# A change to a kernel

A Trainium2 kernel in raw Bass. Each change is traced through the code before it is run; then its result is given, and at the end why.

## The inputs

The reference program's inputs, by name, type and shape:

~~~text
x: float32 [50000, 128]
src: int32 [25000]
dst: int32 [25000]
L0_gnn_W1: float32 [128, 256]
L0_gnn_b1: float32 [256]
L0_gnn_W2: float32 [256, 128]
L0_gnn_b2: float32 [128]
L1_gnn_W_msg: float32 [128, 128]
L1_gnn_b_msg: float32 [128]
L1_gnn_W_att: float32 [256, 1]
L1_gnn_b_att: float32 [1]
L1_gnn_W_ih: float32 [384, 128]
L1_gnn_b_ih: float32 [384]
L1_gnn_W_hh: float32 [384, 128]
L1_gnn_b_hh: float32 [384]
L1_gnn_gamma: float32 [128]
L1_gnn_beta: float32 [128]
~~~

## The kernel

This version passes the check below. Parts that the changes do not touch are left out, as marked.

~~~python
from contextlib import ExitStack
import concourse.bass as bass
import numpy as np
from concourse import mybir
N = 50000
E = 25000
D = 128
P = 128
J = 4
GN = J * P
NG = -(-N // GN)
NP = NG * GN
NT = NG * J
TAIL = N - (NG - 1) * GN
U = 4
KEPT = 58
FREE = NG - KEPT
FIRST_COLS = 7 * J
PAIRS = 5
STEPPED = 2
OH_SLOTS = 2
ET = -(-E // P)
BATCHES = ET // (2 * PAIRS)
REST = ET // 2 - BATCHES * PAIRS
EP = ET * P
EL = EP + P
DM = D + 2
FAST_COLS = ((0, 128), (128, 192), (320, 192))
W = len(FAST_COLS)
WT = W * NG
# ... lines 31 to 36 stand in the diff
PAD_DST = 65535
SKIP = 1 << 20
SURE = 1e30
LN_EPS = 1e-5
BN_EPS = 1e-5
ALU = mybir.AluOpType
ACT = mybir.ActivationFunctionType
AX_X = mybir.AxisListType.X
F32 = mybir.dt.float32
I32 = mybir.dt.int32
F16 = mybir.dt.float16
BF16 = mybir.dt.bfloat16
class Mode:
    def __init__(self, cols, wide, spans, parts, landings):
# ... lines 51 to 53 left out
    def gathered(self, n, g):
        per_group = 16 * self.landings
        return g.dma(4, self.landings) + per_group * n * groups_of_slot(g.slot(4), 4)
def tiles_of(at, n):
    return range(at // P, -(-(at + n) // P))
SLOW = Mode([(P * j, P) for j in range(J)], P, [(0, P)] * J, [[(j, 0)] for j in range(J)], 1)
FAST = Mode(FAST_COLS, WIDE, [(at - P * tiles_of(at, n)[0], P * len(tiles_of(at, n))) for at, n in FAST_COLS],
            [[(w, P * (j - tiles_of(at, n)[0])) for w, (at, n) in enumerate(FAST_COLS) if j in tiles_of(at, n)] for j in range(J)], W)
class Group:
    def __init__(self, i, c, kept=None, unroll=U):
        self.i, self.c, self.unroll = i, c, unroll
        self.index = i * unroll + c
        self.fixed = isinstance(i, int)
        self.kept = self.index >= FREE if self.fixed else kept
    def slot(self, k):
        return self.c % k
    def done(self):
# ... lines 71 to 76 stand in the diff
        return self.i * (16 * n * (self.unroll // k)) + 16 * n * (self.c // k + 1)
    def dma_freed(self, k, n=1):
        return self.i * (16 * n * (self.unroll // k)) + 16 * n * (self.c // k)
class Turn(Group):
    def __init__(self, i, c):
        super().__init__(i, c, unroll=8)
        self.turn = self.index
        self.kept = self.turn >= 2 * FREE or c % 2 == 1 if self.fixed else c % 2 == 1
        if self.fixed and self.turn >= 2 * FREE:
            self.index = self.turn
        else:
            self.index = i * 4 + c // 2 + (FREE if self.kept else 0)
    def fetched(self):
        return Group(self.i, self.c // 2, unroll=4)
def groups_of_slot(u, k):
    return len(range(u, NG, k))
# ... lines 93 to 95 left out
def wait(eng, sem, value):
    if isinstance(value, int) and value <= 0:
        return
    eng.wait_ge(sem, value)
def in_register(eng, value):
    return value if isinstance(value, int) else eng.to_reg(value)
def run_pass(eng, step, lag, kept_only=False, unroll=U):
    def at(i, u, kept=None):
        def group_of(stage_lag):
            g = Group(i, u - stage_lag, kept, unroll)
            return None if g.fixed and not (FREE if kept_only else 0) <= g.index < NG else g
        return group_of
    first, border, last = -(-(lag + unroll) // unroll), FREE // unroll, NG // unroll
    if not kept_only:
        for t in range(first * unroll):
            step(at(t // unroll, t % unroll))
        with eng.Fori(first, border) as i:
            for u in range(unroll):
                step(at(i, u, False))
    for t in range(border * unroll, (border + first) * unroll):
        step(at(t // unroll, t % unroll))
    with eng.Fori(border + first, last) as i:
        for u in range(unroll):
            step(at(i, u, True))
    for t in range(last * unroll, NG + lag):
        step(at(t // unroll, t % unroll))
def run_turns(eng, step, lag):
    def at(i, u):
        def turn_of(stage_lag):
            t = Turn(i, u - stage_lag) if not isinstance(i, int) else Turn(*divmod(i * 8 + u - stage_lag, 8))
            return None if t.fixed and not 0 <= t.turn < NG else t
        return turn_of
    first, last = -(-(lag + 8) // 8), 2 * FREE // 8
    for t in range(first * 8):
        step(at(t // 8, t % 8))
    with eng.Fori(first, last) as i:
# ... lines 132 to 135 left out
def build_gnn(nc, x, xT, src, dst, w1, b1, w2, b2, wmsg, bmsg, watt, batt, wih, bih, whh, bhh, gamma, beta, out):
    ctx = ExitStack()
    with ctx:
        def sb(name, shape, dt=F32):
            return ctx.enter_context(nc.sbuf_tensor(name, shape, dt))
        def sem(name):
            return ctx.enter_context(nc.semaphore(name))
        def sems(name, k):
            return [sem(f"{name}{u}") for u in range(k)]
        XP = nc.dram_tensor("XP", [NG, P, J * D], F32).ap()
        G2 = nc.dram_tensor("G2", [NG, P, J * D], F32).ap()
        MT = nc.dram_tensor("MT", [NG, P, J * DM], F32).ap()
        SUM = nc.dram_tensor("SUM", [NG, P, J * D], F32).ap()
        SUMM = nc.dram_tensor("SUMM", [NG, P, J * DM], F32).ap()
        OWN = nc.dram_tensor("OWN", [NG, P, J * D], F32).ap()
# ... lines 151 to 156 stand in the diff
        g2_rows = G2.rearrange("g p (j d) -> (g p j) d", d=D)
        mt_rows = MT.rearrange("g p (j d) -> (g p j) d", d=DM)
        ad_rows = AD.rearrange("g j p -> (g j) p")
        dq_rows = DQ.rearrange("g j p -> (g j) p")
        sum_rows = SUM.rearrange("g p (j d) -> (g p j) d", d=D)
        summ_rows = SUMM.rearrange("g p (j d) -> (g p j) d", d=DM)
        def group_of_table(table, g):
            return table[bass.ds(g.index, 1)].rearrange("a p n -> (a p) n")
        def row_of_group(table, g):
            return table[bass.ds(g.index, 1)].rearrange("a j p -> a (j p)").to_broadcast([P, GN])
        bank = [ctx.enter_context(nc.psum_tensor(f"bank{b}", [P, 512], F32)) for b in range(8)]
        bank_r, bank_n, bank_z = (bank[2], bank[6]), (bank[5], bank[7]), (bank[3], bank[4])
        ident = sb("ident", [P, P])
        ones = sb("ones", [P, P])
# ... lines 171 to 178 stand in the diff
        b1_sb = sb("b1_sb", [P, 2])
        bih_sb = sb("bih_sb", [P, 3])
        bhh_sb = sb("bhh_sb", [P, 3])
        brz_sb = sb("brz_sb", [P, 2])
        gb_sb = sb("gb_sb", [P, 2])
        batt_sb = sb("batt_sb", [P, 2])
        b2_row = sb("b2_row", [P, D])
        eps_sb = sb("eps_sb", [P, 2])
        ROWI = sb("ROWI", [P, WT], I32)
        LOC = sb("LOC", [P, J * NG])
        WD = sb("WD", [P, J * NG])
        DINV = sb("DINV", [P, NT])
        DSQ = sb("DSQ", [P, NT])
        slow_i = sb("slow_i", [P, 1], I32)
        def several(name, n, shape, dt=F32):
            return [sb(f"{name}{u}", shape, dt) for u in range(n)]
        e_src = sb("e_src", [P, ET], I32)
        e_dst = sb("e_dst", [P, ET], I32)
        e_rowf = sb("e_rowf", [P, ET])
        one_src = sb("one_src", [P, 1], I32)
        one_tab = sb("one_tab", [P, 1], I32)
        one_out = sb("one_out", [P, 1], I32)
        one_f = sb("one_f", [P, 2])
        e_att = sb("e_att", [P, 2])
        def two(name, shape, dt=F32):
            return [sb(f"{name}{u}", shape, dt) for u in range(2)]
# ... lines 205 to 217 left out
        hsum = sb("hsum", [P, NG])
        hsq = sb("hsq", [P, NG])
        bn = sb("bn", [P, 8])
# ... lines 221 to 227 left out
        keep = sb("keep", [P, KEPT * GN])
        def kept(g, at=0, n=GN):
            return keep[:, bass.ds((g.index - FREE) * GN + at, n)]
# ... lines 231 to 270 left out
        step_hi = early("step_hi", [P, OH_SLOTS, 2 * STEPPED, NT + 2], BF16)
        after_lo = oh_lo[:].rearrange("p s n c b -> p (s n c b)").bitcast(F32)
        after_hi = oh_hi[:].rearrange("p s n c b -> p (s n c b)").bitcast(F32)
        win_t, win_u = (after_lo[:, at:at + W * P].rearrange("p (w e) -> p w e", w=W).bitcast(I32) for at in (0, W * P))
        win_sf, win_df, win_ok, win_loc, win_wd = (after_hi[:, at * W * P:(at + 1) * W * P].rearrange("p (w e) -> p w e", w=W)
                                                   for at in range(5))
        after_steps = step_hi[:].rearrange("p s n c -> p (s n c)").bitcast(F32)
        win_eq = after_steps[:, 0:(W + 1) * P].rearrange("p (w e) -> p w e", w=W + 1)
        first_steps.close()
        pages = [sb(f"page{u}", [P, J * DM if 2 <= u < 10 else GN]) for u in range(28)][::-1]
        def names(*counts):
            left = iter(pages)
            return [[next(left)[:, 0:GN] for _ in range(n)] for n in counts]
        s_x, s_o = names(4, 4)
        s_all = s_o + s_x
# ... lines 286 to 294 stand in the diff
        w_loaded = sem("w_loaded")
        consts = sem("consts")
        oh_ready = sem("oh_ready")
        oh_used = sem("oh_used")
        steps_ready = sem("steps_ready")
        deg_plus = sem("deg_plus")
        rooted = sem("rooted")
        coarse = sem("coarse")
        c_rows = sem("c_rows")
        starts_sb = sem("starts_sb")
        windows = sem("windows")
        windows_f = sem("windows_f")
        windows_T = sem("windows_T")
        held_steps = sem("held_steps")
# ... lines 309 to 313 left out
        block = ctx.enter_context(nc.Block())
        gen = {k: sem("q_" + k) for k in "tables clear idx colT rows rows2 msg same prod att attd new out place total".split()}
        x_in, s_st = sems("x_in", 4), sems("s_st", 4) + sems("sst_oiny", 4)
        s_done, s_half, kept_in = sem("s_done"), sem("s_half"), sem("kept_in")
        landed = sems("landed", 4)
        a_st = sems("a_st", 4)
        a_oh, a_agg, a_xbs, a_own, a_trc, a_hid, a_relu, a_out, a_gs, a_rs = (
            sem("a_" + k) for k in "oh agg xb own trc hid relu out g r".split())
        a_xin, dq_st = sems("a_xin", 2), sem("dq_st")
        own_st = sems("own_st_in", 4)
        n_in, n_yst, n_mst = own_st, sems("n_yst", 4), sems("mst_ost", 8)
        n_oh, n_agg, n_zz, n_s6, n_sd, n_dq, n_var, n_root, n_rs, n_yy, n_tr, n_trc, n_mm, n_mc, n_adt, n_ad, n_hn, n_hk = (
            sem("n_" + k) for k in "oh agg zz s6 sd dq var root rs yy tr trc mm mc adt ad hn hk".split())
        h_st, ad_st = sems("h_st", 4), sem("ad_st")
# ... lines 328 to 336 stand in the diff
        def scaled_in(g):
            return s_all[g.slot(8) if g.kept else g.slot(4)]
        def scaled_st(g):
            return s_st[g.slot(8) if g.kept else g.slot(4)]
        def scaled_freed(g):
            first = FREE + (g.slot(8) - FREE) % 8
            return g.i * 16 - 16 * (first // 8) + (ROUND if g.slot(8) < 4 else 0) if g.kept else g.dma_freed(4)
        def scaled_stored(k):
            return 16 * len(range(FREE + (k - FREE) % 8, NG, 8))
        def wait_scaled_stored(eng):
            for k in range(8):
                eng.wait_ge(s_st[k], (ROUND if k < 4 else 0) + scaled_stored(k))
        def messages_stored(k):
            return 16 * len(range(k, NG, 8))
# ... lines 351 to 439 left out
        def _(sp):
            sp.dma_start(dst_e[:], dst[0:EP].rearrange("(p k) -> p k", p=P)).then_inc(loaded, 16)
            sp.dma_start(src_e[:], src[0:EP].rearrange("(p k) -> p k", p=P)).then_inc(loaded, 16)
            for t, a in ((w1_sb, w1), (wih_sb, wih), (whh_sb, whh), (b1_sb, b1), (bih_sb, bih), (bhh_sb, bhh)):
                sp.dma_start(t[:], a).then_inc(w_loaded, 16)
            sp.dma_start(w2_sb[:], w2.rearrange("(k p) o -> p k o", k=2)).then_inc(w_loaded, 16)
# ... lines 446 to 455 left out
            with sp.Fori(0, KEPT // 2) as i:
                for u in range(2):
                    sp.dma_start(keep[:, bass.ds(i * (2 * GN) + u * GN, GN)],
                                 x[bass.ds(i * 2 + (FREE + u), 1)].rearrange("a p n -> (a p) n")).then_inc(kept_in, 16)
            def scale(group_of):
                if (g := group_of(0)) and not g.kept:
                    k = g.slot(4)
                    if not (g.fixed and g.index < 4):
                        wait(sp, s_done, g.freed(4))
                        sp.dma_start(s_x[k], group_of_table(x, g)).then_inc(x_in[k], 16)
                if g := group_of(3):
                    done, half = in_register(sp, g.done()), in_register(sp, g.done() - FREE)
                    wait(sp, s_done, done)
                    if g.kept:
                        wait(sp, s_half, half)
                    sp.dma_start(group_of_table(XP, g), scaled_in(g)).then_inc(scaled_st(g), 16)
            run_pass(sp, scale, 3, unroll=8)
# ... lines 473 to 475 left out
            def conv(group_of):
                if g := group_of(0):
                    k = g.slot(2)
                    wait(sp, a_own, g.freed(2))
                    sp.dma_start(a_xt[k], group_of_table(xT, g)).then_inc(a_xin[k], 16)
                    sp.dma_start(a_dq[k], row_of_group(DQ, g)).then_inc(a_xin[k], 16)
                if (g := group_of(0)) and not g.kept:
                    k = g.slot(4)
                    wait(sp, a_xbs, g.index if g.fixed and g.index < 4 else g.freed(4))
                    sp.dma_start(a_x[k], group_of_table(x, g)).then_inc(x_in[k], 16)
                if g := group_of(6):
                    k = g.slot(4)
                    wait(sp, a_gs, g.done())
                    sp.dma_start(group_of_table(G2, g), a_g[k]).then_inc(a_st[k], 16)
                    wait(sp, a_rs, g.done())
                    sp.dma_start(group_of_table(OWN, g), a_r[k]).then_inc(own_st[k], 16)
            def conv_stored():
                wait_all_dmas(sp, a_st)
# ... lines 494 to 496 left out
            def norm(group_of):
                if g := group_of(0):
                    k = g.slot(4)
                    wait(sp, n_zz, g.freed(4))
                    if g.fixed and g.index < 4:
                        wait(sp, n_agg, g.index)
                    sp.dma_start(n_r[k], group_of_table(OWN, g)).then_inc(n_in[k], 16)
                if g := group_of(6):
                    k = g.slot(4)
                    wait(sp, n_trc, g.done())
                    sp.dma_start(group_of_table(YT, g), n_T[k]).then_inc(n_yst[k], 16)
                if g := group_of(8):
                    k = g.slot(8)
                    wait(sp, n_mc, g.done())
                    sp.dma_start(group_of_table(MT, g), n_m[k][:]).then_inc(n_mst[k], 16)
# ... lines 512 to 517 stand in the diff
                sp.wait_ge(n_yst[k], 16)
                sp.dma_start(c_y[k], YT[k:k + 1].rearrange("a p n -> (a p) n")).then_inc(c_iny[k], 16)
            sp.wait_ge(n_ad, 1)
            whole = len(AD_CHUNKS) - 1
            sp.dma_start(ad_rows[0:whole * P, :].rearrange("(q p) c -> p q c", p=P),
# ... lines 523 to 528 stand in the diff
                wait_all_dmas(sp, h_st, 1, FREE)
            general_clear(sp, 2, SUMM, DM, stored)
            def gru(group_of):
                if g := group_of(0):
                    k = g.slot(4)
# ... lines 534 to 539 stand in the diff
                    wait(sp, c_pz, g.freed(4))
                    if not (g.fixed and g.index < 2):
                        sp.dma_start(c_y[k], group_of_table(YT, g)).then_inc(c_iny[k], 16)
                    if not g.kept:
                        wait(sp, c_t1, g.freed(4))
                        sp.dma_start(c_hn[k], group_of_table(HN, g)).then_inc(h_in[k], 16)
                if (g := group_of(7)) and not g.kept:
                    k = g.slot(4)
                    wait(sp, c_hh, g.done())
                    sp.dma_start(group_of_table(HT, g), c_h[k]).then_inc(h_st[k], 16)
            run_pass(sp, gru, 7)
            wait_all_dmas(sp, h_st, 2, FREE)
            sp.wait_ge(c_sqs, FREE)
            def final(turn_of):
                if g := turn_of(0):
                    k = g.slot(8)
                    if g.fixed and g.turn == 4:
                        sp.wait_ge(c_sgs, NG)
                    wait(sp, o_tr, g.freed(8))
                    if not g.kept:
                        sp.dma_start(o_h[k // 2], group_of_table(HT, g)).then_inc(h_in[k // 2], 16)
                    sp.dma_start(o_y[k], group_of_table(YT, g)).then_inc(o_iny[k], 16)
                if g := turn_of(14):
                    k = g.slot(8)
                    wait(sp, o_oo, g.done())
                    sp.dma_start(group_of_table(out, g), o_o[k]).then_inc(o_st[k], 16)
# ... lines 566 to 569 left out
        def _(pool):
# ... lines 571 to 573 left out
            nc.gpsimd.iota(bound_c[:, 0:1], [[0, 1]], base=FAST_COLS[0][0], channel_multiplier=GN, **exact).then_inc(consts, 1)
            nc.gpsimd.iota(bound_c[:, 1:2], [[0, 1]], base=FAST_COLS[1][0], channel_multiplier=GN, **exact).then_inc(consts, 1)
            nc.gpsimd.iota(bound_c[:, 2:3], [[0, 1]], base=FAST_COLS[2][0], channel_multiplier=GN, **exact).then_inc(consts, 1)
            nc.gpsimd.iota(bound_r[:, 0, :], [[GN, NG]], base=FAST_COLS[0][0], channel_multiplier=0, **exact).then_inc(consts, 1)
            nc.gpsimd.iota(bound_r[:, 1, :], [[GN, NG]], base=FAST_COLS[1][0], channel_multiplier=0, **exact).then_inc(consts, 1)
            nc.gpsimd.iota(bound_r[:, 2, :], [[GN, NG]], base=FAST_COLS[2][0], channel_multiplier=0, **exact).then_inc(consts, 1)
# ... lines 580 to 601 left out
            def gathers(n, rows, sums, sums_by_row, width, used_rows, stored):
                flag = pool.value_load(slow_i[0:1, 0:1], min_val=0, max_val=1)
                with pool.If(flag < 1):
                    stored()
                    for index in range(NG):
                        g = Group(index // U, index % U)
# ... lines 608 to 613 left out
                    for u in range(4):
                        pool.wait_ge(landed[u], 16 * FAST.landings * (n + 1) * groups_of_slot(u, 4))
# ... lines 616 to 618 left out
                with pool.If(flag > 0):
                    for index in range(NG):
                        g = Group(index // U, index % U)
# ... lines 622 to 625 left out
                    for u in range(4):
                        pool.wait_ge(landed[u], 16 * SLOW.landings * (n + 1) * groups_of_slot(u, 4))
            def scaled_rows_stored():
                wait_scaled_stored(pool)
            def conv_rows_stored():
                wait_all_dmas(pool, a_st)
                pool.wait_ge(a_agg, NG)
# ... lines 633 to 641 left out
            gathers(0, xp_rows, SUM, sum_rows, D, a_agg, scaled_rows_stored)
# ... lines 643 to 645 left out
            for turn in range(NG):
                g = Turn(turn // 8, turn % 8)
                if not g.kept:
# ... lines 649 to 651 left out
                nc.gpsimd.tensor_scalar(o_t[g.slot(4)], kept(g) if g.kept else h, bn[:, 5:6], bn[:, 6:7],
                                        ALU.mult, ALU.add).then_inc(o_q, 1)
        @block.scalar
        def _(act):
# ... lines 656 to 669 left out
            def scale(group_of):
                if g := group_of(0):
                    if g.fixed and g.index == 1:
                        act.wait_ge(deg_plus, 2)
                        nc.scalar.activation(root[:, FIRST_COLS:NT], deg[:, FIRST_COLS:NT], ACT.Sqrt).then_inc(rooted, 1)
                    if g.fixed and g.index == FIRST_COLS // J:
# ... lines 676 to 678 left out
                    if not g.kept:
                        wait(act, x_in[g.slot(4)], g.dma(4))
                    elif g.fixed and g.index == FREE:
# ... lines 682 to 684 left out
                    for j in range(3 if g.kept else 0, J):
                        own = slice(j * D, (j + 1) * D)
                        last = nc.scalar.activation(scaled_in(g)[:, own], kept(g, j * D, D) if g.kept else s_x[g.slot(4)][:, own],
                                                    ACT.Copy, scale=DINV[:, bass.ds(g.index * J + j, 1)])
                    last.then_inc(s_done, 1)
            run_pass(act, scale, 0, unroll=8)
            wait_scaled_stored(act)
            def conv(group_of):
# ... lines 693 to 695 left out
                    wait(act, a_hid, g.done())
                    for h, rows in enumerate((a_h0, a_h1)):
                        last = nc.scalar.activation(rows[k], bank[2 + 2 * k + h][:], ACT.Relu, bias=b1_sb[:, h:h + 1])
                    last.then_inc(a_relu, 1)
                if g := group_of(4):
                    k = g.slot(4)
                    wait(act, a_out, g.done())
                    wait(act, a_st[k], g.dma_freed(4))
                    for j in range(J):
                        own = slice(j * D, (j + 1) * D)
                        last = nc.scalar.activation(a_g[k][:, own], bank[6 + g.slot(2)][:, own], ACT.Copy,
                                                    scale=DINV[:, bass.ds(g.index * J + j, 1)])
                    last.then_inc(a_gs, 1)
            run_pass(act, conv, 4)
# ... lines 710 to 715 stand in the diff
                    nc.scalar.activation(st_q[k][:], st_v[k][:], ACT.Sqrt, bias=eps_sb[:, 0:1], scale=1.0 / D).then_inc(n_root, 1)
                if (g := group_of(3)) and not (g.fixed and g.index >= OWN_ROWS):
                    k = g.slot(4)
                    wait(act, n_rs, g.done())
                    wait(act, n_mst[g.slot(8)], g.dma_freed(8))
                    for j in range(J):
                        last = nc.scalar.activation(n_m[g.slot(8)][:, j * DM:j * DM + D], n_z[k][:, j * D:(j + 1) * D], ACT.Identity,
                                                    bias=st_m[k][:, j:j + 1], scale=st_r[k][:, j:j + 1])
                    last.then_inc(n_yy, 1)
                if g := group_of(5):
                    k = g.slot(4)
                    wait(act, n_tr, g.done())
# ... lines 728 to 745 stand in the diff
                hidden(g)
            wait_all_dmas(act, h_st, 1, FREE)
            act.wait_ge(n_adt, 1)
            nc.scalar.activation(n_h[3], bank[3][:], ACT.Copy).then_inc(n_ad, 1)
            for g in late[2:]:
                hidden(g)
            nc.scalar.activation(p_q[0][:, 0:1], eps_sb[:, 0:1], ACT.Sigmoid)
# ... lines 753 to 758 stand in the diff
                    k = g.slot(2)
                    wait(act, c_pz, g.done())
                    wait(act, c_zd, g.freed(2))
                    nc.scalar.activation(c_z[k], bank_z[k][:], ACT.Sigmoid, bias=brz_sb[:, 1:2]).then_inc(c_zs, 1)
                if g := group_of(4):
                    k = g.slot(2)
                    wait(act, c_t2, g.done())
                    nc.scalar.activation(c_t[k], c_t[k], ACT.Tanh, bias=bih_sb[:, 2:3]).then_inc(c_ns, 1)
                if g := group_of(2):
                    k = g.slot(2)
                    wait(act, c_agg, g.done())
                    wait(act, c_pz, g.freed(2))
                    nc.scalar.activation(c_a[k], bank[k][:], ACT.Copy).then_inc(c_aT, 1)
                if g := group_of(3):
                    k = g.slot(2)
                    wait(act, c_pr, g.done())
                    wait(act, c_hh, g.freed(2))
                    nc.scalar.activation(c_r[k], bank_r[k][:], ACT.Sigmoid, bias=brz_sb[:, 0:1]).then_inc(c_rs, 1)
                if g := group_of(0):
                    k = g.slot(4)
                    wait(act, c_ina[k], g.dma(4))
                    wait(act, landed[k], mode.gathered(2, g))
                    wait(act, c_oh, g.freed(2))
                    for w, (at, n) in enumerate(mode.cols):
# ... lines 783 to 788 stand in the diff
                    wait(act, c_sqs, g.done() - 1)
                    n = TAIL if g.fixed and g.index == NG - 1 else GN
                    nc.scalar.activation(c_sq[:, 0:n], kept(g, 0, n) if g.kept else c_h[k], ACT.Square,
                                         accum_out=hsq[:, bass.ds(g.index, 1)]).then_inc(c_sqs, 1)
            act.wait_ge(bn_ok, 1)
            flag = act.value_load(slow_i[0:1, 0:1], min_val=0, max_val=1)
            def batch_root():
                nc.scalar.activation(p_q[0][:, 0:1], eps_sb[:, 0:1], ACT.Sqrt)
                act.wait_ge(bn_v, 1)
                nc.scalar.activation(bn[:, 3:4], bn[:, 2:3], ACT.Sqrt, bias=eps_sb[:, 1:2]).then_inc(bn_r, 1)
            with act.If(flag < 1):
                run_pass(act, lambda group_of: gru(group_of, FAST), 5)
                batch_root()
            with act.If(flag > 0):
                run_pass(act, lambda group_of: gru(group_of, SLOW), 5)
# ... lines 804 to 806 left out
            def final(turn_of):
# ... lines 808 to 811 left out
                if g := turn_of(6):
                    k = g.slot(8)
                    wait(act, o_rs, Group(g.i, g.c // 2 * 2 + 1, unroll=8).pairs())
# ... lines 815 to 822 left out
        def _(dve):
# ... lines 824 to 894 left out
            def in_one_row(t, first, last):
                return t[q].rearrange("p w e -> p (w e)")[:, first:last]
# ... lines 897 to 922 left out
            nc.vector.scalar_tensor_tensor(whh_sb[:], bank[6][:, 0:3 * D], -1.0 / D, whh_sb[:], ALU.mult, ALU.add)
# ... lines 924 to 932 left out
            nc.vector.tensor_copy(wc_sb[:], bank[6][:, 0:3 * D]).then_inc(fold_steps, 1)
# ... lines 934 to 937 left out
            def scale(group_of):
                if g := group_of(0):
                    if g.fixed and g.index == FREE:
                        wait(dve, s_done, FREE)
                    wait(dve, scaled_st(g), scaled_freed(g))
                    for j in range(3):
                        last = nc.vector.tensor_scalar(scaled_in(g)[:, j * D:(j + 1) * D], kept(g, j * D, D),
# ... lines 945 to 959 left out
            run_pass(dve, scale, 0, kept_only=True, unroll=8)
# ... lines 961 to 971 left out
            def both_ways(step, lag, unroll=U):
                flag = dve.value_load(slow_i[0:1, 0:1], min_val=0, max_val=1)
                with dve.If(flag < 1):
                    run_pass(dve, lambda group_of: step(group_of, FAST), lag, unroll=unroll)
                with dve.If(flag > 0):
                    run_pass(dve, lambda group_of: step(group_of, SLOW), lag, unroll=unroll)
            def column(table, g, w):
                return table[:, bass.ds(g.index + w * NG, 1)]
            def conv(group_of, mode):
                if g := group_of(2):
                    k = g.slot(2)
                    wait(dve, a_own, g.done())
                    wait(dve, a_agg, g.done())
                    wait(dve, a_hid, g.freed(2))
                    nc.vector.tensor_tensor(a_T[k], bank[k][:], a_t[k], ALU.add).then_inc(a_trc, 1)
                if g := group_of(0):
                    wait(dve, a_agg, g.freed(2))
# ... lines 989 to 997 left out
                if g := group_of(5):
                    k = g.slot(4)
                    wait(dve, a_xbs, g.done())
                    wait(dve, a_gs, g.done())
# ... lines 1002 to 1007 left out
                if g := group_of(1):
                    k = g.slot(4)
                    if not g.kept:
                        wait(dve, x_in[k], g.dma(4) + ROUND)
                    wait(dve, a_rs, g.freed(4))
                    nc.vector.tensor_tensor(by_tile(a_xb[k]), by_tile(kept(g) if g.kept else a_x[k]), row_b2, ALU.add).then_inc(a_xbs, 1)
            both_ways(conv, 5)
            general_vector(dve, 1, D, link)
            wait_all_dmas(dve, a_st)
            wait_all_dmas(dve, own_st)
            def norm(group_of, mode):
                if g := group_of(2):
                    k = g.slot(4)
                    wait(dve, n_in[k], g.dma(4) + 16 * groups_of_slot(k, 4))
# ... lines 1022 to 1036 left out
                if (g := group_of(3)) and g.fixed and g.index >= OWN_ROWS:
# ... lines 1038 to 1046 left out
                if g is None or g.fixed and g.index >= NG - 7:
                    g = group_of(8)
                    if g and g.fixed and g.index < NG - 7:
# ... lines 1050 to 1062 left out
            def normaliser(g, e, s6, sd, rooted_, dq, var, rs):
# ... lines 1064 to 1068 left out
                if g:
# ... lines 1070 to 1075 left out
                    wait(dve, sd, g.i * (2 * g.unroll) + (2 * g.c + 1))
# ... lines 1077 to 1081 left out
                if g:
                    k = g.slot(4)
                    wait(dve, sd, g.i * (2 * g.unroll) + (2 * g.c + 2))
                    nc.vector.scalar_tensor_tensor(st_v[k][:], st_d[k][:], D / 4.0, st_v[k][:], ALU.mult, ALU.add).then_inc(var, 1)
            both_ways(norm, 8, unroll=8)
# ... lines 1087 to 1090 left out
            dve.wait_ge(n_hk, NG)
            def gru(group_of, mode):
# ... lines 1093 to 1100 left out
                if g := group_of(3):
                    k = g.slot(2)
                    wait(dve, c_rs, g.done())
                    if not g.kept:
                        wait(dve, h_in[g.slot(4)], g.dma(4))
                    nc.vector.scalar_tensor_tensor(c_t[k], kept(g) if g.kept else c_hn[g.slot(4)], bhh_sb[:, 2:3], c_r[k],
# ... lines 1107 to 1110 left out
                if g := group_of(4):
# ... lines 1112 to 1118 left out
                    if not g.kept:
                        wait(dve, h_st[g.slot(4)], g.dma_freed(4) + ROUND)
                        wait(dve, c_sqs, g.freed(4))
                    n = TAIL if g.fixed and g.index == NG - 1 else GN
                    if n < GN:
                        nc.vector.tensor_tensor(kept(g, n, GN - n), c_r[k][:, n:GN], c_t[k][:, n:GN], ALU.add)
                    h = kept(g, 0, n) if g.kept else c_h[g.slot(4)]
# ... lines 1126 to 1151 left out
            def final(turn_of):
                if g := turn_of(2):
                    k = g.slot(4)
                    wait(dve, o_tr, g.done())
                    wait(dve, o_var, Group(g.i, g.c // 2 * 2 - 7, unroll=8).pairs())
# ... lines 1157 to 1188 left out
        def _(pe):
# ... lines 1190 to 1194 left out
            for n in range(BATCHES + 1):
# ... lines 1196 to 1198 left out
                for b in range(tested):
                    for c in range(2):
                        last = nc.tensor.matmul(bank[0][:, 0:NT], oh_lo[:, slot, b, :, c], oh_hi[:, slot, b, :, c],
                                                start=n == 0 and b + c == 0, stop=n == BATCHES and b == pairs - 1 and c == 1,
                                                skip_group_check=True)
                if tested < pairs:
                    pe.wait_ge(steps_ready, n + 1)
                for b in range(tested, pairs):
                    for c in range(2):
                        last = nc.tensor.matmul(bank[2][:, 0:NT + 1], oh_lo[:, slot, b, :, c], step_hi[:, slot, 2 * (b - tested) + c, 0:NT + 1],
                                                start=n == 0 and b == tested and c == 0, stop=n == BATCHES - 1 and b == pairs - 1 and c == 1,
                                                skip_group_check=True)
                last.then_inc(oh_used, 1)
            pe.wait_ge(w_loaded, 16 * W_LOADS)
            nc.tensor.matmul(bank[6][:, 0:3 * D], ones[:], whh_sb[:], start=True, stop=True)
# ... lines 1214 to 1237 left out
            def busy(n, b, width):
                for _ in range(n):
                    nc.tensor.matmul(bank[b][:, 0:width], ident[:], whh_sb[:, 0:width], start=True, stop=True)
            def both_ways(step, lag, unroll=U, begin=lambda: None, end=lambda: None):
                flag = pe.value_load(slow_i[0:1, 0:1], min_val=0, max_val=1)
                with pe.If(flag < 1):
                    begin()
                    run_pass(pe, lambda group_of: step(group_of, FAST), lag, unroll=unroll)
                    end()
                with pe.If(flag > 0):
                    run_pass(pe, lambda group_of: step(group_of, SLOW), lag, unroll=unroll)
                    end()
            def conv(group_of, mode):
                if g := group_of(1):
# ... lines 1252 to 1258 left out
                    last.then_inc(a_agg, 1)
                    if g.fixed and g.index == 0:
                        busy(4, 7, 3 * D)
                if g := group_of(2):
# ... lines 1263 to 1265 left out
                    for h in range(2):
                        last = nc.tensor.matmul(bank[2 + 2 * k + h][:], w1_sb[:, h * P:(h + 1) * P], a_T[k], start=True, stop=True)
                    last.then_inc(a_hid, 1)
                if g := group_of(3):
                    k = g.slot(2)
                    wait(pe, a_relu, g.done())
                    wait(pe, a_gs, g.freed(2))
                    for j in range(J):
                        for h, rows in enumerate((a_h0, a_h1)):
                            last = nc.tensor.matmul(bank[6 + k][:, j * D:(j + 1) * D], rows[k][:, j * P:(j + 1) * P],
                                                    w2_sb[:, h, :], start=(h == 0), stop=(h == 1))
                    last.then_inc(a_out, 1)
            def conv_begin():
                pe.wait_ge(s_half, KEPT)
                wait_scaled_stored(pe)
                busy(8, 7, 3 * D)
            both_ways(conv, 3, begin=conv_begin)
# ... lines 1283 to 1290 stand in the diff
                    wait(pe, n_zz, g.freed(2))
                    wait(pe, n_oh, g.done())
                    wait(pe, landed[g.slot(4)], mode.gathered(1, g))
                    for j, parts in enumerate(mode.parts):
                        for i, (w, at) in enumerate(parts):
                            first = w * mode.wide + at
                            last = nc.tensor.matmul(bank[k][:, j * D:(j + 1) * D], onehot[k][:, first:first + P],
                                                    gath[g.slot(4)][:, w, 0:D], start=(i == 0), stop=(i == len(parts) - 1))
                    last.then_inc(n_agg, 1)
                if g := group_of(4):
                    k = g.slot(2)
                    if mode is FAST and g.fixed and g.index >= NG - 3:
                        pe.wait_ge(n_zz, NG - 1)
                        busy(3, NG % 2, P)
                    wait(pe, n_yy, g.done())
                    wait(pe, n_trc, g.freed(2))
                    for j in range(J):
                        last = nc.tensor.transpose(bank[2 + k][:, j * P:(j + 1) * P], n_m[g.slot(8)][:, j * DM:j * DM + D], ident[:])
                    last.then_inc(n_tr, 1)
                if g := group_of(6):
                    y = n_T[g.slot(4)]
# ... lines 1312 to 1317 stand in the diff
                    last.then_inc(n_mm, 1)
            def norm_end():
                late = [Group(index // 8, index % 8, unroll=8) for index in range(LATE, NG)]
                pe.wait_ge(n_trc, NG)
                for g in late[:2]:
                    recurrent(g)
                pe.wait_ge(n_mc, NG)
                for q, rows in enumerate(AD_CHUNKS):
                    last = nc.tensor.transpose(bank[3][0:rows, q * P:(q + 1) * P], AD_ALL[:, q * P:q * P + rows], ident[:])
                last.then_inc(n_adt, 1)
                for g in late[2:]:
                    recurrent(g)
            both_ways(norm, 6, unroll=8, end=norm_end)
            pe.wait_ge(n_hk, NG)
            general_tensor(pe, 2, DM)
            def gru(group_of, mode):
                g = group_of(0)
                if g and g.fixed and g.index == 0 and mode is FAST:
                    pe.wait_ge(n_ad, 1)
                    for k in range(2):
                        pe.wait_ge(c_iny[k], 16)
                        nc.tensor.matmul(bank_r[k][:], whh_sb[:, 0:D], c_y[k], start=True, stop=False)
                        nc.tensor.matmul(bank_z[k][:], whh_sb[:, D:2 * D], c_y[k], start=True, stop=False)
                if g := group_of(3):
                    k = g.slot(2)
# ... lines 1343 to 1353 stand in the diff
                    if not early_part:
                        nc.tensor.matmul(bank_z[k][:], whh_sb[:, D:2 * D], y, start=True, stop=False)
                    nc.tensor.matmul(bank_z[k][:], wc_sb[:, D:2 * D], a, start=False, stop=True).then_inc(c_pz, 1)
                if g := group_of(1):
                    k = g.slot(2)
                    wait(pe, c_aT, g.freed(2))
                    wait(pe, c_oh, g.done())
                    wait(pe, landed[g.slot(4)], mode.gathered(2, g))
                    for w, (at, n) in enumerate(mode.cols):
                        last = nc.tensor.matmul(bank[k][:, at:at + n], gath[g.slot(4)][:, w, 0:D], onehot[k][:, at:at + n],
                                                start=True, stop=True)
                    last.then_inc(c_agg, 1)
                    if g.fixed and g.index == 0:
                        busy(4, 7, 3 * D)
            both_ways(gru, 3)
            for gates in (c_aT, c_rs, c_t1, c_t2, c_zs):
                pe.wait_ge(gates, NG)
            busy(4, 7, 3 * D)
            def final(turn_of):
                if g := turn_of(1):
# ... lines 1374 to 1377 left out
                    for part in (o_y[k], o_t[g.slot(4)]):
                        if part is o_t[g.slot(4)]:
                            wait(pe, o_q, g.done())
                        for j in range(J):
                            tile = slice(j * P, (j + 1) * P)
                            last = nc.tensor.matmul(out_bank[:, tile], part[:, tile], ident[:], is_transpose=True,
                                                    start=part is o_y[k] and j == 0, stop=part is o_t[g.slot(4)] and j == J - 1,
                                                    skip_group_check=True)
# ... lines 1386 to 1388 left out
def kernel(**inputs):
# ... lines 1390 to 1394 left out
    xT = np.ascontiguousarray(x.reshape(NG, GN, D).transpose(0, 2, 1))
# ... lines 1396 to 1408 left out
    args = [nc.dram_tensor(f"in_{k}", arrays[k].shape, mybir.dt.from_np(arrays[k].dtype), kind="ExternalInput").ap() for k in _INS]
    result = nc.dram_tensor("out_y", [NG, P, J * D], F32, kind="ExternalOutput").ap()
# ... lines 1411 to 1414 left out
~~~

## The check

Each version is built for the chip and then run in the instruction-level simulator with its race detector on. The run must end, and the outputs must be finite and agree with the reference within bounds. A version can fail by a data race, a semaphore race, a deadlock, NaN or inf, wrong values, a read of memory that it has not written, or a refusal by the build. The simulator fills memory that was never written with NaN and refuses most reads of bytes that still belong to an earlier tile.

## Change 1, to the kernel above

~~~diff
--- before.py
+++ after.py
@@ -31,6 +31,8 @@
 WIDE = 2 * P
 BACK = max(at % P for at, n in FAST_COLS)
 LATE = NG - 4
+GATES_OF_SLOT = [len(range(first, LATE, 4)) for first in (4, 2)]
+GATES = sum(GATES_OF_SLOT)
 OWN_ROWS = NG - 2
 AD_CHUNKS = [min(P, NT - at) for at in range(0, NT, P)]
 NOWHERE = 1000.0
@@ -71,6 +73,16 @@
         return self.i * self.unroll + (self.c + 1)
     def freed(self, k):
         return self.i * self.unroll + (self.c + 1 - k)
+    def gate_early(self):
+        return self.c % 2 == 0 and not (self.fixed and not 2 <= self.index < LATE)
+    def gate(self):
+        return self.i * (self.unroll // 2) + self.c // 2
+    def gate_slot(self):
+        return self.c // 2 % 2
+    def gate_dma(self):
+        return 16 * (self.i * (self.unroll // 4) + (self.c // 2 - 1) // 2 + 1)
+    def gate_dma_freed(self):
+        return 16 * (self.i * (self.unroll // 4) + (self.c // 2 - 1) // 2)
     def pairs(self):
         return self.i * (self.unroll // 2) + (self.c + 1) // 2
     def dma(self, k, n=1):
@@ -151,6 +163,7 @@
         YT = nc.dram_tensor("YT", [NG, P, GN], F32).ap()
         HT = nc.dram_tensor("HT", [FREE, P, GN], F32).ap()
         HN = nc.dram_tensor("HN", [FREE, P, GN], F32).ap()
+        HR = nc.dram_tensor("HR", [NG, P, GN], F32).ap()
         AD = nc.dram_tensor("AD", [NG, J, P], F32).ap()
         DQ = nc.dram_tensor("DQ", [NG, J, P], F32).ap()
         xp_rows = XP.rearrange("g p (j d) -> (g p j) d", d=D)
@@ -171,8 +184,9 @@
         after = sb("after", [P, P])
         iota_b = sb("iota_b", [P, BACK + WIDE])
         part_n = sb("part_n", [P, 1])
-        w1_sb = sb("w1_sb", [P, 2 * P])
-        w2_sb = sb("w2_sb", [P, 2, D])
+        w12_sb = sb("w12_sb", [P, GN])
+        w1_sb = w12_sb[:, 0:2 * P]
+        w2_sb = w12_sb[:, 2 * P:GN].rearrange("p (h d) -> p h d", h=2)
         wc_sb = sb("wc_sb", [P, 3 * D])
         watt_sb = sb("watt_sb", [P, 2])
         whh_sb = sb("whh_sb", [P, 3 * D])
@@ -286,9 +300,11 @@
         a_x, a_xb, a_t, a_T, a_h0, a_h1, a_g, a_r, a_xt, a_dq = names(4, 4, 2, 2, 2, 2, 4, 4, 2, 2)
         n_r, n_z, n_T, n_h = names(4, 4, 4, 4)
         n_m = pages[18:26]
+        n_gr = [page[:, 0:GN] for page in pages[16:18]]
         AD_ALL = DSQ
         c_y, c_ad, c_h, c_hn, c_a, c_r, c_z, c_t, (c_sq,) = names(4, 4, 4, 4, 2, 2, 2, 2, 1)
         c_sg = pages[25:27]
+        c_gr = (pages[27][:, 0:GN], w12_sb[:])
         o_t, y_late, o_h, y_soon, o_o = names(4, 4, 4, 4, 8)
         o_y = y_soon + y_late
         loaded = sem("loaded")
@@ -328,9 +344,12 @@
         c_iny, c_ina, h_in = sems("c_iny", 4), sems("c_ina", 4), sems("h_in", 4)
         c_sgs, c_oh, c_agg, c_aT, c_pr, c_pz, c_pi, c_rs, c_zs, c_t1, c_t2, c_ns, c_ds, c_zd, c_hh, c_sqs = (
             sem("c_" + k) for k in "sg oh agg aT pr pz pi rs zs t1 t2 ns d zd hh sqs".split())
+        n_gp, gr_copied, gr_moved = a_agg, a_gs, a_st[0:2]
         bn_v, bn_r, bn_ok = sem("bn_v"), sem("bn_r"), sem("bn_ok")
         o_iny, o_st = sems("o_iny", 4) + s_st[4:], n_mst
         o_q, o_tr, o_s6, o_sd, o_dq, o_var, o_root, o_rs, o_oo = (sem("o_" + k) for k in "q tr s6 sd dq var root rs oo".split())
+        def rows_stored(k):
+            return 16 * groups_of_slot(k, 4)
         W_LOADS = 15
         CONSTS = 15
         ROUND = 16 * FREE // 4
@@ -512,6 +531,9 @@
                     if not g.kept:
                         wait(sp, n_hk, g.done())
                         sp.dma_start(group_of_table(HN, g), n_h[g.slot(4)]).then_inc(h_st[g.slot(4)], 16)
+                    if g.gate_early():
+                        wait(sp, gr_copied, NG + g.gate())
+                        sp.dma_start(group_of_table(HR, g), n_gr[g.gate_slot()]).then_inc(gr_moved[g.gate_slot()], 16)
             run_pass(sp, norm, 8, unroll=8)
             sp.wait_ge(n_zz, NG)
             for k in range(2):
@@ -523,6 +545,8 @@
                          n_h[3][:, 0:whole * P].rearrange("p (q c) -> p q c", c=P)).then_inc(ad_st, 16)
             sp.dma_start(ad_rows[whole * P:NT, :], n_h[3][0:AD_CHUNKS[-1], whole * P:GN]).then_inc(ad_st, 16)
             def stored():
+                for k in range(2):
+                    sp.wait_ge(gr_moved[k], rows_stored(k) + 16 * GATES_OF_SLOT[k])
                 wait_all_dmas(sp, n_yst)
                 wait_all_dmas(sp, n_mst)
                 sp.wait_ge(ad_st, 32)
@@ -534,6 +558,9 @@
                     wait(sp, c_sgs, g.index if g.fixed and g.index < 4 else g.freed(4))
                     sp.dma_start(c_ad[k], row_of_group(AD, g))\
                       .then_inc(c_ina[k], 16)
+                    if g.gate_early():
+                        wait(sp, gr_copied, NG + GATES + g.gate() - 2)
+                        sp.dma_start(c_gr[g.gate_slot()], group_of_table(HR, g)).then_inc(gr_moved[g.gate_slot()], 16)
                 if g := group_of(2):
                     k = g.slot(4)
                     wait(sp, c_ds, g.freed(4))
@@ -710,6 +737,14 @@
             wait_all_dmas(act, a_st)
             wait_all_dmas(act, own_st)
             def norm(group_of):
+                g = group_of(7)
+                if g and not (g.fixed and g.index >= LATE):
+                    hidden(g)
+                if g and g.gate_early():
+                    k = g.gate_slot()
+                    wait(act, n_gp, NG + g.gate())
+                    wait(act, gr_moved[k], rows_stored(k) + g.gate_dma_freed())
+                    nc.scalar.activation(n_gr[k], bank[7 - k][:], ACT.Copy).then_inc(gr_copied, 1)
                 if g := group_of(2):
                     k = g.slot(4)
                     wait(act, n_var, g.done())
@@ -728,18 +763,12 @@
                     wait(act, n_yst[k], g.dma_freed(4))
                     wait(act, n_mm, g.freed(4))
                     nc.scalar.activation(n_T[k], bank[2 + g.slot(2)][:], ACT.Copy).then_inc(n_trc, 1)
-                g = group_of(7)
-                if g and not (g.fixed and g.index >= LATE - 2):
-                    hidden(g)
-                g = group_of(10)
-                if g and g.fixed and LATE - 2 <= g.index < LATE:
-                    hidden(g)
             def hidden(g):
                 k = g.slot(4)
                 wait(act, n_hn, g.done())
                 if not g.kept:
                     wait(act, h_st[k], g.dma_freed(4))
-                nc.scalar.activation(kept(g) if g.kept else n_h[k], bank[6 + g.slot(2)][:], ACT.Copy).then_inc(n_hk, 1)
+                nc.scalar.activation(kept(g) if g.kept else n_h[k], bank[6 + g.gate_slot()][:], ACT.Copy).then_inc(n_hk, 1)
             run_pass(act, norm, 6, unroll=8)
             late = [Group(index // 8, index % 8, unroll=8) for index in range(LATE, NG)]
             for g in late[:2]:
@@ -753,6 +782,8 @@
             wait_all_dmas(act, n_yst)
             wait_all_dmas(act, n_mst)
             wait_all_dmas(act, h_st, 1, FREE)
+            for k in range(2):
+                act.wait_ge(gr_moved[k], rows_stored(k) + 16 * GATES_OF_SLOT[k])
             general_act(act, 2)
             def gru(group_of, mode):
                 if g := group_of(4):
@@ -783,6 +814,10 @@
                         last = nc.scalar.activation(c_sg[g.slot(2)][:, at:at + n], c_ad[k][:, at:at + n], ACT.Sigmoid,
                                                     bias=gath[k][:, w, D:D + 1])
                     last.then_inc(c_sgs, 1)
+                if (g := group_of(2)) and g.gate_early():
+                    k = g.gate_slot()
+                    wait(act, gr_moved[k], rows_stored(k) + 16 * GATES_OF_SLOT[k] + g.gate_dma())
+                    nc.scalar.activation(bank_r[0][:], c_gr[k], ACT.Copy).then_inc(gr_copied, 1)
                 if g := group_of(5):
                     k = g.slot(4)
                     wait(act, c_hh, g.done())
@@ -1283,8 +1318,11 @@
             pe.wait_ge(a_gs, NG)
             general_tensor(pe, 1, D)
             def recurrent(g):
-                wait(pe, n_hk, g.freed(2))
-                nc.tensor.matmul(bank[6 + g.slot(2)][:], whh_sb[:, 2 * D:3 * D], n_T[g.slot(4)], start=True, stop=True).then_inc(n_hn, 1)
+                if g.c % 2:
+                    wait(pe, n_hk, g.freed(1))
+                else:
+                    wait(pe, gr_copied, NG + min(g.gate() - 1, GATES) if g.fixed else NG + g.gate() - 1)
+                nc.tensor.matmul(bank[6 + g.gate_slot()][:], whh_sb[:, 2 * D:3 * D], n_T[g.slot(4)], start=True, stop=True).then_inc(n_hn, 1)
             def norm(group_of, mode):
                 if g := group_of(0):
                     k = g.slot(2)
@@ -1312,6 +1350,9 @@
                     wait(pe, n_trc, g.done())
                     if not (g.fixed and g.index >= LATE):
                         recurrent(g)
+                    if g.gate_early():
+                        wait(pe, n_hk, g.freed(1))
+                        nc.tensor.matmul(bank[7 - g.gate_slot()][:], whh_sb[:, 0:D], y, start=True, stop=True).then_inc(n_gp, 1)
                     wait(pe, n_mc, g.freed(2))
                     for j in range(J):
                         last = nc.tensor.matmul(bank[4 + g.slot(2)][:, 2 * j:2 * j + 2], y[:, j * P:(j + 1) * P], watt_sb[:], start=True, stop=True)
@@ -1343,11 +1384,14 @@
                     y, a = c_y[g.slot(4)], c_a[k]
                     early_part = mode is FAST and g.fixed and g.index < 2
                     wait(pe, c_iny[g.slot(4)], g.dma(4))
-                    wait(pe, c_rs, g.freed(2))
-                    if not early_part:
-                        nc.tensor.matmul(bank_r[k][:], whh_sb[:, 0:D], y, start=True, stop=False)
+                    if g.gate_early():
+                        wait(pe, gr_copied, NG + GATES + g.gate())
+                    else:
+                        wait(pe, c_rs, g.freed(2))
+                        if not early_part:
+                            nc.tensor.matmul(bank_r[k][:], whh_sb[:, 0:D], y, start=True, stop=False)
                     wait(pe, c_aT, g.done())
-                    nc.tensor.matmul(bank_r[k][:], wc_sb[:, 0:D], a, start=False, stop=True).then_inc(c_pr, 1)
+                    nc.tensor.matmul(bank_r[k][:], wc_sb[:, 0:D], a, start=False, stop=True, skip_group_check=g.gate_early()).then_inc(c_pr, 1)
                     wait(pe, c_t2, g.freed(2))
                     nc.tensor.matmul(bank_n[k][:], wc_sb[:, 2 * D:3 * D], a, start=True, stop=True).then_inc(c_pi, 1)
                     wait(pe, c_zs, g.freed(2))
~~~

### Trace

1. Hunks in order.
 - Constants `GATES_OF_SLOT`, `GATES`.
 - `Group.gate_early`, `gate`, `gate_slot`, `gate_dma`, `gate_dma_freed`.
 - New DRAM table `HR` of `[NG, P, GN]`.
 - `w1_sb` and `w2_sb` become views of `w12_sb`.
 - `n_gr` on pages 16 and 17; `c_gr` on page 27 and `w12_sb`.
 - `n_gp`, `gr_copied`, `gr_moved` reuse `a_agg`, `a_gs`, `a_st[0:2]`; `rows_stored` added.
 - SP norm stores HR; `stored()` waits for those stores; SP gru loads HR.
 - ACT norm moves `hidden` to the step's head and adds a gate copy; hidden banks become `6 + g.gate_slot()`.
 - ACT waits for the HR stores; ACT gru copies `c_gr` into `bank_r[0]`.
 - PE `recurrent` gets new waits and banks; PE norm gets the gate matmul on `bank[7 - g.gate_slot()]`; PE gru skips the whh matmul on early gates.

2. Numbers. NG = 98, FREE = 40, LATE = 94. `range(4, 94, 4)` has 23 entries and `range(2, 94, 4)` has 23, so GATES = 46, for even indices 2..92. `gate()` is index/2: 1 at index 2, 46 at 92, equal to the count after that group. Slot of 2 is 1, slot of 4 is 0. `gate_dma`: index 2 gives 16, 4 gives 16, 6 gives 32. Index 8 with unroll 8 (i=1, c=0) gives 16*(2-1+1) = 32. Index 92 with unroll 4 (i=23, c=0) gives 16*(23-1+1) = 368 = 16*23. These agree.

3. Reused semaphores. Does a late conv wait see a new increment? `a_agg` and `a_gs` stand at 98 when norm starts; the same engines, PE and ACT, go on raising them. `a_st[0]` and `a_st[1]` stand at 400 (25 groups each). HR stores depend on norm gathers, which follow `conv_rows_stored`, and ACT and DVE both wait for `a_st` before norm. One slot's stores are serial, since ACT waits `rows_stored(k) + g.gate_dma_freed()` before refilling `n_gr[k]`. The loads are serial too: SP waits for the copy of two gates back. No mixed 16s arise.

4. Norm banks on PE. Group 2: hidden in bank 7, gate in bank 6. Group 3: hidden in 7. Group 4: hidden in 6, gate in 7. Group 5: hidden in 6. Hidden 4 needs bank 6 free of gate 2; it waits `NG + gate - 1` = 99, the copy of gate 2. Hidden 5 waits `n_hk` >= 5, hidden 4 read. Gate 4 in bank 7 waits `n_hk` >= 4, hidden 3 read. While ACT reads one bank, PE can write only the other. Tail: hidden 94 in bank 7 waits 98+46, gate 92 copied out of bank 7. Hidden 96 in bank 6 comes after 95 waited for `n_hk` 95, so 93 has been read; the `min` caps its wait at 144, which is reached.

5. Can the moved ACT block deadlock? At ACT step t it needs PE step t-1 on group t-7: `n_trc` of t-7 (ACT step t-2), gate t-9 copied (ACT step t-2), hidden t-8 (ACT step t-1). PE stage 4 of step t-1 needs `n_yy` of t-5, ACT step t-2. Near the end, PE at group 95 (step 99) waits `n_zz` 97, which rests on DVE work at step 98; DVE bodies are partly left out, but its printed ACT inputs lie at or before step 99. With ACT lag 6, steps end at 103, and group 92 is handled at 99, so all 46 copies occur. No cycle shows.

6. Buffers. Names of norm take pages 0..15, `n_m` takes 18..25, so 16 and 17 are free; they were `a_g[0:2]`, whose stores ACT awaited. In gru they are `c_a`, written by ACT after it waits 400+368. Page 27 is beyond `c_sg` (25, 26). `w12_sb` is last read by conv matmuls, long before. The space total is unchanged: 512 columns either way.

7. Seeding PSUM. `nc.scalar.activation(bank_r[0][:], c_gr[k], ACT.Copy)` followed by a matmul with `start=False`. The Trainium skill, on the PSUM page, says engine writes leave the written bits alone and that an accumulate adds only where the bit is set. Group 0 ran `start=True` over all 512 columns of bank 2, then `start=False`; nothing clears the bits before group 2. The seed is therefore added to. Output is fp32, legal for ACT. `skip_group_check` covers the missing start. Groups 94 and 96 use start again.

8. Order on bank 2. ACT step t copies for t-2; group t-4's sigmoid ran at step t-1 on the same queue and had waited for `c_pr`. PE then waits `NG + GATES + g.gate()`. So dropping the `c_rs` wait on this path is covered.

9. Are HR stores complete before loads? SP's `stored` carries the new wait. Whether `general_clear` calls it on both branches is left out, though the YT and HN loads rest on the same call.

10. Non-fixed groups. `gate_early` is `self.c % 2 == 0 and not (self.fixed and ...)`: inside a `Fori` no index bound applies. Do all loops stay within 2..92? PE gru takes it at lag 3: t at most 95 gives 92. ACT gru at lag 2: t = 95 gives 93, odd, and 94 gives 92. ACT norm at lag 7 ends at 88, SP norm at lag 8 at 87. SP gru uses it in `group_of(0)`: `run_pass(sp, gru, 7)` has last = 98//4 = 24, so `sp.Fori(13, 24)` at i = 23 covers t = 92..95. At u = 2 the group is index 94, not fixed, c = 2, and `gate_early()` is true.

11. Follow index 94. SP waits `gr_copied` >= 98+46+47-2 = 189, which is met when gate 45 (group 90) has been copied. It then issues `c_gr[1] <- HR[94]`. Who writes HR[94]? SP norm reaches 94 only as a fixed group (t = 102), where `2 <= self.index < LATE` is false, so no store is made. HR is an internal DRAM tensor with no other writer shown. The row is inside the table's bounds but was never written.

12. Is the data used? ACT's copies stop at 92, and PE treats 94 as not early, so the NaN bytes stay in `w12_sb`. The final values would not change. The read itself still happens on every run, by a DMA whose source holds only the simulator's fill.

13. Weighing. Banks, counts, seeding and buffer reuse close. The one thing left is the certain DMA read of the never-written row HR[94] late in SP's gru loop. If the check polices DMA sources, this is expected to stop the run as an unwritten read, with NaN on the way as the neighbouring label. If it looks only at consumed values, the version would pass. The forecast leans to the unwritten read.

Verdict before the run: it reads memory that it has not written, or goes out of bounds (chance of passing: 37 in 100).

### Result

The version produced NaN or inf.

~~~text
NonfiniteError: HR has 65536 nan elements, 100%
~~~

## Trying a fix

Step 11 found this fault. The 65536 nan elements of HR, 100% of the read, are one row of P * GN = 128 * 512, namely HR[94]. Loading at stage lag 2 bounds `sp.Fori(13, 24)` at index 93, which matches ACT's copy stage.

~~~diff
--- before.py
+++ after.py
@@ -559,9 +559,9 @@
                     sp.dma_start(c_ad[k], row_of_group(AD, g))\
                       .then_inc(c_ina[k], 16)
+                if g := group_of(2):
+                    k = g.slot(4)
                     if g.gate_early():
                         wait(sp, gr_copied, NG + GATES + g.gate() - 2)
                         sp.dma_start(c_gr[g.gate_slot()], group_of_table(HR, g)).then_inc(gr_moved[g.gate_slot()], 16)
-                if g := group_of(2):
-                    k = g.slot(4)
                     wait(sp, c_ds, g.freed(4))
                     wait(sp, c_pz, g.freed(4))
~~~

The last loop step, t = 95, now handles group 93; group 94 comes at t = 96 as a fixed group and is refused by `gate_early`. Index 92 is still loaded, so all 46 loads and their counts remain. At loop start c = -2 still gives the right gate and slot. The new risk is a deadlock, since the load comes later, but its wait concerns a copy four groups back. A fault hidden behind the first read error remains possible. Chance of passing: 87 in 100.

The patched version passed the check.

The pass confirms that the load of row 94 was the only fault the check met; the patched version was not run on a chip. The patch cures it: the stray load and its extra 16 on `gr_moved[1]` are gone, and all 46 gates remain. It gives up two steps of lead between each `HR` load and ACT's copy. `gate_early` is still unbounded inside a `Fori`, so the same slip could return at another lag.

## Why change 1 failed

The rule is that internal DRAM must be written before a DMA reads it, even if nothing uses the bytes; it comes from the message and the simulator's fill. Before the change there was no `HR`, and the neighbouring `HN` load is guarded by `not g.kept`, which holds inside a `Fori` too. By the code, the failing version's bytes stay unused in `w12_sb` and the row is in bounds, so only the checker objects (chip not run).

The trace in hindsight. The forecast was right that the run fails, and on the cause; the message calls the event NaN in `HR` where the trace expected an unwritten read with NaN beside it. Steps 10 and 11 decided it, and both hold. Step 5 rested partly on left-out DVE bodies and step 9 on the left-out `general_clear`. Step 13 left open whether a DMA source is checked; the message settles that it is. The patched version keeps the reused semaphores, the `start=False` seed in `bank_r[0]` and the bank alternation of the failing version, so the check accepts them there.

To carry over. When a predicate bounds an index only for fixed groups, work out the last index each engine's `Fori` reaches at its own lag and unroll, and check that every row loaded there is also stored by the producing pass.
